# A change to a kernel

A Trainium2 kernel in Tile for eight cores. Each change is traced through the code before it is run; then its result is given, and at the end why.

## The inputs

From the reference program:

~~~python
kernel_name = 'mk_vit_tower_d1_tok_img512_r4_8ef23f'
~~~

The reference program's inputs, by name, type and shape, before any split over the cores:

~~~text
x: bfloat16 [64, 3, 224, 224]
L0_tok_conv_w: bfloat16 [768, 128]
L0_tok_conv_b: bfloat16 [128]
L0_tok_cls_token: bfloat16 [1, 1, 128]
L0_tok_pos_embed: bfloat16 [1, 197, 128]
L0_tok_ln1_w: bfloat16 [4, 128]
L0_tok_ln1_b: bfloat16 [4, 128]
L0_tok_qkv_w: bfloat16 [4, 128, 384]
L0_tok_qkv_b: bfloat16 [4, 384]
L0_tok_proj_w: bfloat16 [4, 128, 128]
L0_tok_proj_b: bfloat16 [4, 128]
L0_tok_ln2_w: bfloat16 [4, 128]
L0_tok_ln2_b: bfloat16 [4, 128]
L0_tok_fc1_w: bfloat16 [4, 128, 256]
L0_tok_fc1_b: bfloat16 [4, 256]
L0_tok_fc2_w: bfloat16 [4, 256, 128]
L0_tok_fc2_b: bfloat16 [4, 128]
L0_tok_norm_w: bfloat16 [128]
L0_tok_norm_b: bfloat16 [128]
L0_ffn_Wr: bfloat16 [128, 8]
L0_ffn_W1: bfloat16 [8, 128, 512]
L0_ffn_b1: bfloat16 [8, 512]
L0_ffn_W2: bfloat16 [8, 512, 128]
L0_ffn_b2: bfloat16 [8, 128]
~~~

## The kernel

This version passes the check below. Parts that the changes do not touch are left out, as marked.

~~~python
import numpy as np
import concourse.bass as bass
import concourse.tile as tile
from contextlib import ExitStack
from concourse import mybir
_N_CORES = 8
F32 = mybir.dt.float32
BF = mybir.dt.bfloat16
I32 = mybir.dt.int32
OP = mybir.AluOpType
AF = mybir.ActivationFunctionType
AX = mybir.AxisListType
L = 4
G = 4
GI = 2
NT = 197
NS = 198
TP = 99
TK = 4
TC = 396
TW = 400
EPS = 1e-5
def input_shard_spec():
    return {"x": (("core_a", "core_b", "hbm"), None, None, None)}
C_ME, C_MO, C_VC, C_KC, C_ID, C_PAD = 0, 1, 2, 10, 74, 202
ROUNDS = 8
C_TH = 206
C_MIN, C_ADD = C_TH + 7 * ROUNDS, C_TH + 7 * ROUNDS + 4
C_N = C_ADD + 8
D_U, D_IO, D_N = 0, 128, 192
CAP = 64
FAR = 512.0
E = 8
# ... lines 34 to 50 left out
def _constants2():
    c = np.zeros((128, D_N), np.float32)
    p = np.arange(128)
    c[:, D_U:D_U + 128] = p[:, None] < p[None, :]
    c[:, D_IO:D_IO + CAP] = np.arange(CAP)
    return c.astype(mybir.dt.np(BF))
class Ctx:
    cur = 0
class GroupPool:
    def __init__(self, c, pool, mod):
        self.c, self.pool, self.mod = c, pool, mod
    def tile(self, shape, dt, tag=None, name=None, bufs=None):
        if tag is not None:
            tag = f"{tag}_{self.c.cur % self.mod}"
        return self.pool.tile(shape, dt, tag=tag, name=name, bufs=bufs)
def normalise(c, P, h, dst, dt, tag, pool, dep):
    nc = c.nc
    o = Ctx()
    def stats():
        sm = c.small
        st = sm.tile([TP, TK, 6], F32, tag="st", name="st")
        o.mv = sm.tile([TP, TK, 2], F32, tag="mv", name="mv")
        for k in range(TK):
            nc.vector.bn_stats(out=st[:, k, :], in_=h[:, k, :])
        for k in range(TK):
            nc.vector.bn_aggr(out=o.mv[:, k, :], in_=st[:, k, :])
        o.rstd = sm.tile([TP, TK], F32, tag="rstd", name="rstd")
        o.ve = sm.tile([TP, TK], F32, tag="ve", name="ve")
        nc.vector.tensor_scalar(out=o.ve[:], in0=o.mv[:, :, 1], scalar1=EPS, scalar2=None, op0=OP.add)
    def power():
        nc.gpsimd.tensor_tensor(out=o.rstd[:], in0=o.ve[:], in1=c.mhalf[0:TP, :], op=OP.pow)
        if tag == "h":
            dst.t = h
        elif tag == "d":
            dst.t = pool.tile([128, TK, 128], dt, tag=tag, name=tag)[0:TP]
        else:
            dst.t = pool.tile([TP, TK, 128], dt, tag=tag, name=tag)
    def scale(k):
        def fn(e):
            q = nc.gpsimd if e == "POOL" else nc.vector
            q.tensor_scalar(out=dst.t[:, k, :], in0=h[:, k, :], scalar1=o.mv[:, k, 0:1], scalar2=o.rstd[:, k:k + 1], op0=OP.subtract, op1=OP.mult)
        return fn
# ... lines 93 to 95 left out
def copy_on(nc, e):
    return nc.scalar.copy if e == "ACT" else nc.vector.tensor_copy
def to_columns(c, P, y, out, deps):
    nc = c.nc
    ps = Slot()
    def pe():
        ps.t = c.mm.tile([128, TK, 100], BF, tag="mm", name="pst")
        for k in range(TK):
            nc.tensor.transpose(ps.t[:, k, 0:TP], y.t[:, k, :], c.idb[0:TP, 0:TP])
    def act(e):
        copy_on(nc, e)(out=out[:, 0:TC].rearrange("p (q k) -> p q k", k=TK), in_=ps.t[:, :, 0:TP].rearrange("p k q -> p q k"))
    a = P.add("PE", 0.6, pe, deps, acq=ps)
    return P.add({"ACT": 0.38, "DVE": 0.48}, None, act, [a], rel=ps)
def rows_matmul(c, P, h, cols, parts, deps, row=None, key=None):
    nc = c.nc
    ps = Slot()
    def pe():
        ps.t = c.mm.tile([TP, TK, 128], F32, tag="mm", name="psr")
        if row is not None:
            nc.tensor.matmul(ps.t[:], lhsT=c.first[:, 0:TP], rhs=row.unsqueeze(1).broadcast_to([128, TK, 128]), start=True, stop=False, skip_group_check=True)
        for k in range(TK):
            for q, w in enumerate(parts):
                nc.tensor.matmul(ps.t[:, k, :], lhsT=(cols if key is None else cols[key])[q][:, k:TC:TK], rhs=w, start=(row is None and k == 0 and q == 0), stop=(q == len(parts) - 1), skip_group_check=True)
    def dve():
        nc.vector.tensor_tensor(out=h[:], in0=h[:], in1=ps.t[:], op=OP.add)
    a = P.add("PE", 0.55 * len(parts) + (0.6 if row is not None else 0.1), pe, deps, acq=ps)
    return P.add("DVE", 0.6, dve, [a], rel=ps)
def load_images(c, ins):
    nc = c.nc
    x, wp, xp = ins["x"], c.wp, c.xp
    c.cst = wp.tile([128, C_N], F32, name="cst")
    nc.scalar.dma_start(out=c.cst[:], in_=nc.inline_tensor(_constants(), name="cstab")[:])
    c.raw = []
    for t in range(G):
        raw = xp.tile([84, 3584], BF, name=f"raw{t}")
# ... lines 131 to 134 left out
        if t == 0:
            c.cw = xp.tile([128, 6, 128], BF, name="cw")
            c.cb = xp.tile([1, 2, 128], BF, name="cb")
            pos = c.pos = xp.tile([TP, TK, 128], BF, name="pos")
            nc.vector.memset(pos[:], 0.0)
            nc.scalar.dma_start(out=c.cw[:], in_=ins["L0_tok_conv_w"].rearrange("(q p) d -> p q d", p=128))
            nc.scalar.dma_start(out=c.cb[:, 0, :], in_=ins["L0_tok_conv_b"][:].unsqueeze(0))
            nc.scalar.dma_start(out=c.cb[:, 1, :], in_=ins["L0_tok_cls_token"][0])
            pe = ins["L0_tok_pos_embed"][0]
            for i in range(GI):
                a, e = NS * i, NS * i + NT
                p0, p1 = -(-a // TK), e // TK
                if a % TK:
                    n = p0 * TK - a
                    nc.scalar.dma_start(out=pos[p0 - 1:p0, TK - n:TK, :], in_=pe[0:n, :].unsqueeze(0))
                nc.scalar.dma_start(out=pos[p0:p1, :, :], in_=pe[p0 * TK - a:p1 * TK - a, :].rearrange("(p k) d -> p k d", k=TK))
                if e % TK:
                    nc.scalar.dma_start(out=pos[p1:p1 + 1, 0:e - p1 * TK, :], in_=pe[p1 * TK - a:NT, :].unsqueeze(0))
            load_weights(c, ins)
    c.xt = [xp.tile([128, 6, TC], BF, name=f"xt{g}") for g in range(G)]
    c.sel = xp.tile([1, 2, TC], BF, name="sel")
# ... lines 156 to 163 left out
def embed(c, P, g, ready):
# ... lines 165 to 167 left out
    for half in range(2):
        o = Ctx()
        def perm(half=half, o=o):
            o.t = xp.tile([84, 14, 128], BF, tag=f"perm{half}", name="perm")
            nc.vector.tensor_copy(out=o.t[:].rearrange("p x (r q) -> p r x q", q=16), in_=c.raw[g][:, 1792 * half:1792 * half + 1792].rearrange("p (r x q) -> p r x q", r=8, q=16))
        pt = P.add("DVE", 0.55, perm, c.permuted[half], at=4.2 + 1.7 * g + 0.8 * half)
        c.permuted[half] = []
        for g0 in range(0, 14, 7):
            sl = Slot()
            def tr(o=o, sl=sl, g0=g0):
                sl.t = c.mm.tile([128, 7, 84], BF, tag="mm", name="psx")
                for gx in range(7):
                    nc.tensor.transpose(sl.t[:, gx, :], o.t[:, g0 + gx, :], c.idb[0:84, 0:84])
            def ev(e, half=half, g0=g0, sl=sl):
                for i in range(2):
                    base = NS * i + 1
                    src = sl.t[:].rearrange("p x (i c y) -> p i c y x", i=2, c=3)[:, i]
                    dst = xt[:, :, base:base + 196].rearrange("p (c f) (y x) -> p c f y x", f=2, x=14)[:, :, half, :, g0:g0 + 7]
                    copy_on(nc, e)(out=dst, in_=src)
# ... lines 187 to 190 left out
    def conv():
        so.t = c.mm.tile([TP, 4, 128], F32, tag="mm", name="pse")
        for k in range(TK):
            for q in range(6):
                nc.tensor.matmul(so.t[:, k, :], lhsT=xt[:, q, k:TC:TK], rhs=c.cw[:, q, :], start=(k == 0 and q == 0), stop=(q == 5), skip_group_check=True)
    def add():
        nc.vector.tensor_tensor(out=h[:], in0=so.t[:], in1=c.posb[:], op=OP.add)
    m = P.add("PE", 3.4, conv, evs, acq=so)
    return P.add("DVE", 0.6, add, [m, ready], rel=so)
def positions(c, P):
    nc = c.nc
    so = Slot()
    c.posb = c.xp.tile([TP, TK, 128], F32, name="posb")
    def mm():
        so.t = c.mm.tile([TP, 4, 128], F32, tag="mm", name="psp")
        for k in range(TK):
            for q in range(2):
                nc.tensor.matmul(so.t[:, k, :], lhsT=c.sel[:, q, k:TC:TK], rhs=c.cb[:, q, :], start=(k == 0 and q == 0), stop=(q == 1), skip_group_check=True)
    def add():
        nc.vector.tensor_tensor(out=c.posb[:], in0=so.t[:], in1=c.pos[:], op=OP.add)
    m = P.add("PE", 0.9, mm, at=6.5, acq=so)
    return P.add("DVE", 0.6, add, [m], rel=so)
def attention(c, P, g, l, dep):
    nc = c.nc
    W = c.W
    h, yt, q, ke, ko, ot = c.h[g], c.yt[g], c.q[g], c.ke[g], c.ko[g], c.ot[g]
    y = Ctx()
    yd, st = normalise(c, P, h, y, BF, "y", c.act, dep)
    ty = to_columns(c, P, y, yt, yd + list(c.wready[l][0][0:2]))
    s = {n: Slot() for n in ("q", "k", "v", "b", "c", "s", "o0", "o1", "p0", "p1")}
    T = Ctx()
# ... lines 222 to 224 left out
    def mm_q():
        s["q"].t = c.mm.tile([128, 512], F32, tag="mm", name="psq")
        nc.tensor.matmul(s["q"].t[:, 0:TC], lhsT=W.qkv[:, l, 0:128], rhs=yt[:, 0:TC], start=True, stop=True)
    def ev_q(e):
        if e == "ACT":
            nc.scalar.activation(out=q[:, 0:TC], in_=s["q"].t[:, 0:TC], func=AF.Identity, bias=W.bias[:, l:l + 1])
        else:
            nc.vector.tensor_scalar(out=q[:, 0:TC], in0=s["q"].t[:, 0:TC], scalar1=W.bias[:, l:l + 1], scalar2=None, op0=OP.add)
    def mm_k():
        s["k"].t = c.mm.tile([128, 512], F32, tag="mm", name="psk")
        nc.tensor.matmul(s["k"].t[:, 0:TC], lhsT=W.qkv[:, l, 128:256], rhs=yt[:, 0:TC], start=True, stop=True)
    def ev_k(x, col):
        def fn(e):
            if e == "ACT":
                nc.scalar.activation(out=x[:, 0:TC], in_=s["k"].t[:, 0:TC], func=AF.Copy, scale=c.cst[:, col:col + 1])
            else:
                nc.vector.tensor_scalar(out=x[:, 0:TC], in0=s["k"].t[:, 0:TC], scalar1=c.cst[:, col:col + 1], scalar2=None, op0=OP.mult)
        return fn
    def mk_kc(e_):
        q_ = nc.gpsimd if e_ == "POOL" else nc.vector
        T.kc = c.act.tile([128, GI, 64], BF, tag="kc", name="kc")
        for i in range(GI):
            for e, kx in enumerate((ke, ko)):
                q_.tensor_tensor(out=T.kc[:, i, :].rearrange("p (j e m) -> p e j m", e=2, m=8)[:, e],
                                        in0=kx[:, NS * i + 192:NS * i + 200].unsqueeze(1).broadcast_to([128, 4, 8]),
                                        in1=c.kcm[:].rearrange("p (j e m) -> p e j m", e=2, m=8)[:, e], op=OP.mult)
    def mk_yc(e_):
        q_ = nc.gpsimd if e_ == "POOL" else nc.vector
        T.yc = c.act.tile([128, GI, 8, 8], BF, tag="yc", name="yc")
        for i in range(GI):
            q_.tensor_copy(out=T.yc[:, i], in_=yt[:, NS * i + 192:NS * i + 200].unsqueeze(1).broadcast_to([128, 8, 8]))
    def mm_v():
        s["v"].t = c.mm.tile([128, GI, 128], F32, tag="mm", name="psv")
        for i in range(GI):
            nc.tensor.matmul(s["v"].t[:, i, :], lhsT=yt[:, NS * i:NS * i + 128], rhs=wv, start=(i == 0), stop=True, skip_group_check=True)
    def ev_v(e):
        copy_on(nc, e)(out=va[:, :, :, 0:16], in_=s["v"].t[:].rearrange("p i (h d) -> p i h d", d=16))
    def mm_b():
        s["b"].t = c.mm.tile([128, GI, 64], F32, tag="mm", name="psb")
        for i in range(GI):
            for e in range(2):
                nc.tensor.matmul(s["b"].t[64 * e:64 * e + 64, i, :], lhsT=yt[:, NS * i + 128:NS * i + 192], rhs=wvp[:, e], start=(i == 0), stop=True, skip_group_check=True)
    def ev_b(q_):
        for e in range(2):
            copy_on(nc, q_)(out=vb[64 * e:64 * e + 64, :, :, e, 0:16], in_=s["b"].t[64 * e:64 * e + 64].rearrange("p i (j d) -> p i j d", d=16))
    def mm_c():
        s["c"].t = c.mm.tile([128, 128], F32, tag="mm", name="psc")
        for i in range(GI):
            nc.tensor.matmul(s["c"].t[64 * i:64 * i + 64, :], lhsT=T.yc[:, i].rearrange("p h m -> p (h m)"), rhs=wv, start=True, stop=True, skip_group_check=True)
    def ev_c():
        nc.vector.tensor_tensor(out=vc[:, 0, :, 0:16], in0=s["c"].t[:].rearrange("p (h d) -> p h d", d=16),
                                in1=c.cst[:, C_VC:C_VC + 8].unsqueeze(2).broadcast_to([128, 8, 16]), op=OP.mult)
    def mm_s():
        s["s"].t = c.mm.tile([128, NS], F32, tag="mm", name="pss")
        for i in range(GI):
            if c.safe:
                nc.tensor.matmul(s["s"].t[64 * i:64 * i + 64, :], lhsT=c.heads8[:], rhs=T.mt[i][:], start=True, stop=False, skip_group_check=True)
            nc.tensor.matmul(s["s"].t[64 * i:64 * i + 64, :], lhsT=T.kc[:, i, :], rhs=q[:, NS * i:NS * i + NS], start=not c.safe, stop=True, skip_group_check=True)
    def ex_s():
        T.pc = c.pp.tile([128, NS], BF, tag="pc", name="pc")
        nc.scalar.activation(out=T.pc[:], in_=s["s"].t[:], func=AF.Exp, scale=0.25)
    def new_S(S):
        S.t = [c.mm.tile([128, 512], F32, tag="mm", name="S") for b in range(2)]
    def mm_pb(S, jj):
        def fn():
            new_S(S)
            if c.safe:
                bias_pb(S, jj)
            for i in range(GI):
                for e, kx in enumerate((ke, ko)):
                    for b in range(2):
                        j = 2 * jj + b
                        nc.tensor.matmul(S.t[b][64 * e:64 * e + 64, NS * i:NS * i + NS], lhsT=kx[32 * j:32 * j + 32, NS * i + 128:NS * i + 192],
                                         rhs=q[32 * j:32 * j + 32, NS * i:NS * i + NS], start=not c.safe, stop=True, skip_group_check=True)
        return fn
    def mm_pa(S, i, jj):
        def fn():
            new_S(S)
            if c.safe:
                bias_pa(S, i, jj)
            for e, kx in enumerate((ke, ko)):
                for b in range(2):
                    j = 2 * jj + b
                    nc.tensor.matmul(S.t[b][:, NS * e:NS * e + NS], lhsT=kx[32 * j:32 * j + 32, NS * i:NS * i + 128],
                                     rhs=q[32 * j:32 * j + 32, NS * i:NS * i + NS], start=not c.safe, stop=True, skip_group_check=True)
        return fn
    def ex(S, store, key, tag):
        def fn():
            store[key] = c.pp.tile([128, 2, 396], BF, tag=tag, name=tag, bufs=2 if tag == "pb" else 3)
            for b in range(2):
                nc.scalar.activation(out=store[key][:, b], in_=S.t[b][:, 0:396], func=AF.Exp, scale=0.25)
        return fn
    pb, pa = {}, {}
    def pv(i):
        def fn():
            O = s[f"o{i}"].t = c.mm.tile([128, 2, 136], F32, tag="mm", name="O")
            r = 64 * i
            for n, n0 in enumerate((0, 70)):
                nc.tensor.matmul(O[:, n, :], lhsT=T.pc[r:r + 64, n0:n0 + 128], rhs=vc[r:r + 64, 0].rearrange("p h d -> p (h d)"), start=True, stop=False, skip_group_check=True)
                for hh in range(8):
                    j, e = hh // 2, hh % 2
                    nc.tensor.matmul(O[:, n, 17 * hh:17 * hh + 17], lhsT=pa[i, j // 2][:, j % 2, NS * e + n0:NS * e + n0 + 128], rhs=va[:, i, hh, :], start=False, stop=False, skip_group_check=True)
                for j in range(4):
                    nc.tensor.matmul(O[:, n, 34 * j:34 * j + 34], lhsT=pb[j // 2][:, j % 2, NS * i + n0:NS * i + n0 + 128], rhs=vb[:, i, j].rearrange("p e d -> p (e d)"), start=False, stop=True, skip_group_check=True)
        return fn
    on = {}
    def norm_o(i):
        def fn():
            O = s[f"o{i}"].t
            R = c.rall[:, l, GI * g + i]
            nc.vector.reciprocal(R, O[:].rearrange("p s (h d) -> p s h d", d=17)[:, :, :, 16])
            on[i] = c.act.tile([128, 2, 128], BF, tag=f"on{i}", name="on")
            nc.vector.tensor_tensor(out=on[i][:].rearrange("p s (h d) -> p (s h) d", d=16), in0=O[:].rearrange("p s (h d) -> p (s h) d", d=17)[:, :, 0:16],
                                    in1=R.rearrange("p s h -> p (s h)").unsqueeze(2).broadcast_to([128, 16, 16]), op=OP.mult)
        return fn
    def tr_o(i):
        def fn():
            t = s[f"p{i}"].t = c.mm.tile([128, NS], BF, tag="mm", name="pso")
            for n, n0 in enumerate((0, 70)):
                nc.tensor.transpose(t[:, n0:n0 + 128], on[i][:, n, :], c.idb[:])
        return fn
    def ev_o(i):
        def fn(e):
            copy_on(nc, e)(out=ot[:, NS * i:NS * i + NS], in_=s[f"p{i}"].t[:])
        return fn
    def bias_pb(S, jj):
        for b in range(2):
            for i in range(GI):
                for e in range(2):
                    nc.tensor.matmul(S.t[b][64 * e:64 * e + 64, NS * i:NS * i + NS], lhsT=c.heads[:, 2 * (2 * jj + b) + e, 0:64], rhs=T.mt[i][:], start=True, stop=False, skip_group_check=True)
    def bias_pa(S, i, jj):
        for b in range(2):
            for e in range(2):
                nc.tensor.matmul(S.t[b][:, NS * e:NS * e + NS], lhsT=c.heads[:, 2 * (2 * jj + b) + e, :], rhs=T.mt[i][:], start=True, stop=False, skip_group_check=True)
    def maxima(i, h2, S):
        def pe():
            S.t = [c.mm.tile([128, 512], F32, tag="mm", name="smax") for n in range(2)]
            for n, n0 in enumerate((0, 70)):
                for e, kx in enumerate((ke, ko)):
                    nc.tensor.matmul(S.t[n][:, NS * e:NS * e + NS], lhsT=q[32 * h2:32 * h2 + 32, NS * i + n0:NS * i + n0 + 128], rhs=kx[32 * h2:32 * h2 + 32, NS * i:NS * i + NS], start=True, stop=True, skip_group_check=True)
        def dve():
            if h2 == 0:
                T.mx[i] = c.act.tile([128, 2, 8], F32, tag=f"mx{i}", name="mx")
            for n in range(2):
                nc.vector.tensor_reduce(out=T.mx[i][:, n, 2 * h2:2 * h2 + 2], in_=S.t[n][:, 0:2 * NS].rearrange("p (e n) -> p e n", e=2)[:, :, 0:NT], axis=AX.X, op=OP.max)
        return pe, dve
    def neg(i):
        def fn():
            T.mn[i] = c.act.tile([128, 2, 8], BF, tag=f"mn{i}", name="mn")
            nc.vector.tensor_scalar(out=T.mn[i][:], in0=T.mx[i][:], scalar1=-1.0, scalar2=None, op0=OP.mult)
        return fn
    def mtr(i, S):
        def pe():
            S.t = c.mm.tile([8, NS], BF, tag="mm", name="mtr")
            for n, n0 in enumerate((0, 70)):
                nc.tensor.transpose(S.t[:, n0:n0 + 128], T.mn[i][:, n, :], c.idb[:])
        def dve():
            T.mt[i] = c.act.tile([8, NS], BF, tag=f"mt{i}", name="mt")
            nc.vector.tensor_copy(out=T.mt[i][:], in_=S.t[:])
        return pe, dve
    A = P.add
    kq = A("PE", 0.33, mm_k, [ty], acq=s["k"])
    qq = A("PE", 0.33, mm_q, [ty], acq=s["q"])
    k2 = A({"ACT": 0.48, "DVE": 0.54}, None, ev_k(ke, C_ME), [kq])
    k1 = A({"ACT": 0.48, "DVE": 0.54}, None, ev_k(ko, C_MO), [kq])
    k3 = A("PE", 0.0, lambda: None, [k1, k2], rel=s["k"])
    qe = A({"ACT": 0.48, "DVE": 0.54}, None, ev_q, [qq], rel=s["q"])
    yc = A({"POOL": 0.36, "DVE": 0.25}, None, mk_yc, [ty])
    kc = A({"POOL": 0.95, "DVE": 0.45}, None, mk_kc, [k1, k2])
    vq = A("PE", 0.37, mm_v, [ty], acq=s["v"])
    bq = A("PE", 0.35, mm_b, [ty], acq=s["b"])
    safe = []
    if c.safe:
        T.mx, T.mn, T.mt = {}, {}, {}
        for i in range(GI):
            prev = None
            for h2 in range(4):
                S = Slot(2)
                f1, f2 = maxima(i, h2, S)
                prev = A("DVE", 1.0, f2, [A("PE", 0.7, f1, [k1, k2, qe], acq=S), prev], rel=S)
            S = Slot()
# ... lines 406 to 408 left out
    for jj in range(2):
        S = Slot(2)
# ... lines 411 to 419 left out
    for i in range(GI):
        Pd = []
        for jj in range(2):
            S = Slot(2)
# ... lines 424 to 432 left out
def mlp(c, P, gs, l, deps):
    nc = c.nc
    W = c.W
    S, hid, ms = {}, {}, []
    for g, dep in zip(gs, deps):
        P.g = g
        y = Ctx()
        S[g] = Slot(2)
        yd, st = normalise(c, P, c.h[g], y, BF, "y", c.act, dep)
        ty = to_columns(c, P, y, c.yt[g], yd + list(c.wready[l][1][0:2]))
        def fc1(g=g):
            S[g].t = [c.mm.tile([128, 512], F32, tag="mm", name="S") for b in range(2)]
            for f in range(2):
                nc.tensor.matmul(S[g].t[f][:, 0:TC], lhsT=W.fc1[:, l, 128 * f:128 * f + 128], rhs=c.yt[g][:, 0:TC], start=True, stop=True)
        ms.append(P.add("PE", 0.77, fc1, [ty], acq=S[g]))
    def gelu(g):
        def fn():
            hid[g] = []
            for f in range(2):
                z = c.act.tile([128, TC], BF, tag=f"hid{f}", name=f"hid{f}")
                nc.scalar.activation(out=z[:], in_=S[g].t[f][:, 0:TC], func=AF.Gelu, bias=W.bias[:, 8 + 2 * l + f:9 + 2 * l + f])
                hid[g].append(z)
        return fn
    out, prev = [], None
    for g, m in zip(gs, ms):
        P.g = g
# ... lines 459 to 461 left out
def load_weights(c, ins):
    nc = c.nc
    W = c.W = Ctx()
    wp = c.wp
    T = "L0_tok_"
    W.qkv = wp.tile([128, L, 384], BF, name="wqkv")
    W.proj = wp.tile([128, L, 128], BF, name="wproj")
    W.fc1 = wp.tile([128, L, 256], BF, name="wfc1")
    W.fc2 = wp.tile([128, L, 2, 128], BF, name="wfc2")
    W.rowb = wp.tile([128, 8, 128], BF, name="rowb")
    nc.gpsimd.memset(W.rowb[:], 0.0)
    vr = W.vrows = wp.tile([32, 128], BF, name="vrows")
# ... lines 474 to 482 left out
    q.dma_start(out=W.proj[:], in_=ins[T + "proj_w"].rearrange("l p d -> p l d"))
    q.dma_start(out=W.rowb[0:1, 0:4, :], in_=ins[T + "proj_b"][:, :].unsqueeze(0))
    q.dma_start(out=W.rowb[0:1, 4:8, :], in_=ins[T + "fc2_b"][:, :].unsqueeze(0))
    q.dma_start(out=W.fc2[:], in_=ins[T + "fc2_w"].rearrange("l (f p) d -> p l f d", f=2))
def prepare_weights(c, P):
    nc, W, wp = c.nc, c.W, c.wp
    c.idb = wp.tile([128, 128], BF, name="idb")
    c.kcm = wp.tile([128, 64], BF, name="kcm")
    c.mhalf = wp.tile([128, TK], F32, name="mhalf")
    nc.vector.memset(c.mhalf[:], -0.5)
    c.ones = wp.tile([128, 128], BF, name="ones")
    nc.vector.memset(c.ones[:], 1.0)
    c.first = wp.tile([128, 128], BF, name="first")
    nc.vector.memset(c.first[:], 0.0)
    nc.vector.memset(c.first[0:1, :], 1.0)
    W.vec = wp.tile([128, 32], F32, name="wvec")
    vb = wp.tile([128, 32], BF, name="wvecb")
    W.bias = wp.tile([128, 16], F32, name="wbias")
    bv = wp.tile([128, 4], BF, name="wbv")
    s = [Slot() for _ in range(5)]
    def ident():
        nc.vector.tensor_copy(out=c.idb[:], in_=c.cst[:, C_ID:C_ID + 128])
        nc.vector.tensor_copy(out=c.kcm[:], in_=c.cst[:, C_KC:C_KC + 64])
    def tr():
        s[0].t = c.mm.tile([128, 32], BF, tag="mm", name="psw")
        nc.tensor.transpose(s[0].t[:], W.vrows[:], c.idb[0:32, 0:32])
    def ev():
        nc.vector.tensor_copy(out=W.vec[:], in_=s[0].t[:])
        nc.vector.tensor_copy(out=vb[:], in_=s[0].t[:])
    def biases():
        pb = s[1].t = c.mm.tile([128, 16], F32, tag="mm", name="pswb")
        for l in range(L):
            for j, (w, n) in enumerate(((W.qkv[:, l, 0:128], 4), (W.qkv[:, l, 256:384], 4), (W.fc1[:, l, 0:128], 12), (W.fc1[:, l, 128:256], 12))):
                col = (l, 4 + l, 8 + 2 * l, 9 + 2 * l)[j]
                nc.tensor.matmul(pb[:, col:col + 1], lhsT=w, rhs=vb[:, n + l:n + l + 1], start=True, stop=True, skip_group_check=True)
    def ev_biases():
        nc.vector.tensor_tensor(out=W.bias[:], in0=s[1].t[:], in1=W.vec[:, 16:32], op=OP.add)
        nc.vector.tensor_copy(out=bv[:], in_=W.bias[:, 4:8])
    def project():
        s[2].t = c.mm.tile([1, 4, 128], F32, tag="mm", name="pswr")
        for l in range(L):
            nc.tensor.matmul(s[2].t[:, l, :], lhsT=bv[:, l:l + 1], rhs=W.proj[:, l, :], start=True, stop=True, skip_group_check=True)
    def ev_project():
        nc.vector.tensor_tensor(out=W.rowb[0:1, 0:4, :], in0=W.rowb[0:1, 0:4, :], in1=s[2].t[:], op=OP.add)
    def fold(l, w, col):
        def fn():
            nc.vector.tensor_scalar(out=w[:, l, :], in0=w[:, l, :], scalar1=W.vec[:, col + l:col + l + 1], scalar2=None, op0=OP.mult)
        return fn
    A = P.add
# ... lines 532 to 542 left out
def setup_state(c):
    nc, st = c.nc, c.st
    def per_group(name, shape, dt):
        return [st.tile(shape, dt, name=f"{name}{g}") for g in range(G)]
# ... lines 547 to 555 left out
    c.rall = st.tile([128, L, 8, 2, 8], F32, name="rall")
# ... lines 557 to 566 left out
    def __init__(self, n=1):
        self.n, self.t = n, None
# ... lines 569 to 571 left out
    def __init__(self, c, banks):
        self.c, self.banks, self.tasks, self.g, self.ready = c, banks, [], 0, 0.0
    def add(self, eng, dur, fn, deps=(), acq=None, rel=None, tab=None, at=0.0):
        t = Task()
        t.alts = eng if isinstance(eng, dict) else {eng: dur}
        t.eng, t.dur, t.fn, t.acq, t.rel, t.tab, t.g = None, min(t.alts.values()), fn, acq, rel, tab, self.g
        t.deps = [d for d in deps if d is not None]
        t.at, t.users, t.left, t.end, t.i = at, [], len(t.deps), None, len(self.tasks)
        for d in t.deps:
            d.users.append(t)
        self.tasks.append(t)
        return t
# ... lines 584 to 644 left out
    def run(self, bias):
        done = self.order(bias)
        c, last, credit = self.c, 0.0, 0.0
        with c.tc.manual_schedule():
            for t in done:
                c.cur = t.g
                if t.eng == "PE":
                    credit = min(credit + (t.start - last) * FILL, FILL_MAX)
                    while credit >= FILL_DUR:
                        c.nc.tensor.matmul(c.junk[:, 0:FILL_N], lhsT=c.idle[:, 0:128], rhs=c.idle[:, 0:FILL_N], start=True, stop=True, skip_group_check=True)
                        credit -= FILL_DUR
                    last = t.end
                t.fn(t.eng) if len(t.alts) > 1 else t.fn()
LAT = 0.19
PE_SPEED = 0.65
FILL, FILL_N, FILL_DUR, FILL_MAX = 0.8, 256, 0.13, 3.0
TABLE = 6.0
WEIGHT = {"POOL": 1.0, "DVE": 2.0, "ACT": 1.5}
def check_sums(c, P):
    nc = c.nc
    S, T = Slot(), Ctx()
    r = c.rall[:].rearrange("p l i s h -> p (l i s h)")
    n = L * G * GI * 16
    T.c = c.wp.tile([128, 2], F32, name="ok")
    T.n = c.wp.tile([1, 2], F32, name="okn")
    c.unsafe = c.wp.tile([1, 1], I32, name="unsafe")
    def count(j, bound, op):
        def fn():
            junk = c.wp.tile([128, n], BF, name=f"okj{j}")
            nc.vector.tensor_scalar(out=junk[:], in0=r, scalar1=bound, scalar2=0.0, op0=op, op1=OP.add, accum_out=T.c[:, j:j + 1])
        return fn
    def total():
        S.t = c.mm.tile([1, 2], F32, tag="mm", name="okt")
        nc.tensor.matmul(S.t[:], lhsT=c.ones32[:, 0:1], rhs=T.c[:], start=True, stop=True)
    def flag():
        nc.vector.tensor_copy(out=T.n[:], in_=S.t[:])
        nc.vector.tensor_tensor(out=T.n[:, 0:1], in0=T.n[:, 0:1], in1=T.n[:, 1:2], op=OP.add)
        nc.vector.tensor_scalar(out=c.unsafe[:], in0=T.n[:, 0:1], scalar1=256.0 * n - 0.5, scalar2=None, op0=OP.is_lt)
    a = P.add("DVE", 0.7, count(0, float(np.exp(-60.0)), OP.is_ge), c.normed)
    b = P.add("DVE", 0.7, count(1, float(np.exp(40.0)), OP.is_le), c.normed)
    t = P.add("PE", 0.3, total, [a, b], acq=S)
    P.add("DVE", 0.4, flag, [t], rel=S)
def layers(c, P, gs):
    d = {}
    for g in gs:
        P.g = g
        d[g] = embed(c, P, g, c.positions)
    for l in range(L):
        for g in gs:
            P.g = g
            d[g] = attention(c, P, g, l, d[g])
        d = dict(zip(gs, mlp(c, P, gs, l, [d[g] for g in gs])))
    if c.stop == "tower":
        return
    for g in gs:
        P.g = g
        logits(c, P, g, final_attention(c, P, g, d[g]))
PAIRS = ((0, 1), (2, 3))
LEAD = (0, 0.28, 1.03, 1.38)
BIAS = 6.0
PSB, PSM = 7, 1
def final_attention(c, P, g, dep):
    nc = c.nc
    h, xt, x2 = c.h[g], c.yt[g], c.q[g]
    y, y2, T = Ctx(), Ctx(), Ctx()
    yd, st = normalise(c, P, h, y, F32, "h", None, dep)
    def affine_w(e):
        (nc.gpsimd if e == "POOL" else nc.vector).tensor_tensor(out=h[:], in0=h[:], in1=c.nw[:, 0, :].unsqueeze(1).broadcast_to([TP, TK, 128]), op=OP.mult)
    def affine_b(e):
        (nc.gpsimd if e == "POOL" else nc.vector).tensor_tensor(out=h[:], in0=h[:], in1=c.nw[:, 1, :].unsqueeze(1).broadcast_to([TP, TK, 128]), op=OP.add)
    af = P.add({"POOL": 1.22, "DVE": 0.6}, None, affine_b, [P.add({"POOL": 1.22, "DVE": 0.6}, None, affine_w, yd)])
    yd, st = normalise(c, P, h, y2, BF, "y", c.act, af)
    ty = to_columns(c, P, y2, xt, yd)
    sx, sp = Slot(), Slot()
    def double():
        nc.vector.tensor_scalar(out=x2[:, 0:TC], in0=xt[:, 0:TC], scalar1=-2.0, scalar2=None, op0=OP.mult)
    def square():
        T.sq = c.fin.tile([128, TC], F32, tag="sq", name="sq")
        nc.scalar.activation(out=T.sq[:], in_=xt[:, 0:TC], func=AF.Square)
    KT = ((0, 128), (128, NT - 128))
    def tokens():
        sx.t = c.mm.tile([128, GI, 2, 128], BF, tag="mm", name="psx")
        for u in range(GI):
            for t, (n0, n) in enumerate(KT):
                nc.tensor.transpose(sx.t[0:n, u, t, :], xt[:, NS * u + n0:NS * u + n0 + n], c.idb[:])
    def values():
        T.xv = c.fin.tile([128, GI, 2, 129], BF, tag="xv", name="xv")
        nc.gpsimd.memset(T.xv[:, :, :, 128:129], 1.0)
    def ev_values(t):
        n = KT[t][1]
        def fn(e):
            copy_on(nc, e)(out=T.xv[0:n, :, t, 0:128], in_=sx.t[0:n, :, t, :])
        return fn
    def norms():
        sp.t = c.mm.tile([128, GI, 2], F32, tag="mm", name="pssq")
        for u in range(GI):
            for t, (n0, n) in enumerate(KT):
                nc.tensor.matmul(sp.t[0:n, u, t:t + 1], lhsT=T.sq[:, NS * u + n0:NS * u + n0 + n], rhs=c.ones32[:, 0:1], start=True, stop=True, skip_group_check=True)
    def ev_norms():
        T.sc = c.small.tile([128, GI, 2], F32, tag="sc", name="sc")
        for t, (n0, n) in enumerate(KT):
            nc.vector.tensor_copy(out=T.sc[0:n, :, t], in_=sp.t[0:n, :, t])
    A = P.add
# ... lines 748 to 758 left out
    for u in range(GI):
        S, so, st = Slot(2), Slot(), Slot()
        X = Ctx()
        def gram(u=u, S=S):
            S.t = [c.mm.tile([128, 512], F32, tag="mm", name="S") for t in range(2)]
            for t, (n0, n) in enumerate(KT):
                nc.tensor.matmul(S.t[t][0:n, 0:NS], lhsT=x2[:, NS * u + n0:NS * u + n0 + n], rhs=xt[:, NS * u:NS * u + NS], start=True, stop=False, skip_group_check=True)
                nc.tensor.matmul(S.t[t][0:n, 0:NS], lhsT=c.ones32[:, 0:n], rhs=T.sq[:, NS * u:NS * u + NS], start=False, stop=True, skip_group_check=True)
        def expo(u=u, S=S, X=X):
            X.d = c.fin.tile([128, TK, 128], F32, tag="d", name="d").rearrange("p k d -> p (k d)")[:, 0:2 * NS].rearrange("p (t n) -> p t n", t=2)
            X.e = c.fin.tile([128, 2, NS], BF, tag="e", name="e")
            for t, (n0, n) in enumerate(KT):
                nc.scalar.activation(out=X.d[0:n, t, :], in_=S.t[t][0:n, 0:NS], func=AF.Relu, bias=T.sc[0:n, u, t:t + 1])
            for t, (n0, n) in enumerate(KT):
                nc.scalar.activation(out=X.d[0:n, t, :], in_=X.d[0:n, t, :], func=AF.Exp, scale=-1.0)
            for t, (n0, n) in enumerate(KT):
                nc.scalar.activation(out=X.e[0:n, t, :], in_=X.d[0:n, t, :], func=AF.Exp, bias=c.mone[0:n, :])
        def pv(u=u, so=so, X=X):
            so.t = c.mm.tile([128, 2, 129], F32, tag="mm", name="O")
            for s in range(2):
                for t, (n0, n) in enumerate(KT):
                    nc.tensor.matmul(so.t[:, s, :], lhsT=X.e[0:n, t, 70 * s:70 * s + 128], rhs=T.xv[0:n, u, t, :], start=(t == 0), stop=(t == 1), skip_group_check=True)
        def norm_o(so=so, X=X):
            R = c.small.tile([128, 2], F32, tag="R2", name="R2")
            nc.vector.reciprocal(R[:], so.t[:, :, 128])
            X.on = c.act.tile([128, 2, 128], BF, tag="on", name="on")
            nc.vector.tensor_tensor(out=X.on[:], in0=so.t[:, :, 0:128], in1=R[:].unsqueeze(2).broadcast_to([128, 2, 128]), op=OP.mult)
        def tr(st=st, X=X):
            st.t = c.mm.tile([128, NS], BF, tag="mm", name="pso")
            for s in range(2):
                nc.tensor.transpose(st.t[:, 70 * s:70 * s + 128], X.on[:, s, :], c.idb[:])
        def ev(e, u=u, st=st):
            copy_on(nc, e)(out=c.ot[g][:, NS * u:NS * u + NS], in_=st.t[:])
# ... lines 792 to 796 left out
        outs.append(A({"ACT": 0.22, "DVE": 0.17}, None, ev, [t], rel=st))
    return rows_matmul(c, P, h, [c.ot[g]], [c.idb[:]], outs)
def logits(c, P, g, dep):
    nc = c.nc
    y, sf, sl = Ctx(), Slot(), Slot()
    T = Ctx()
    yd, _ = normalise(c, P, c.h[g], y, F32, "d", c.fin, dep)
    def copy():
        nc.gpsimd.tensor_copy(out=c.xb[g][:], in_=y.t)
    def transpose():
        sf.t = c.mm.tile([128, TK, 100], F32, tag="mm", name="psf")
        for k in range(TK):
            nc.tensor.transpose(sf.t[:, k, 0:TP], y.t[:, k, :], c.id32[0:TP, 0:TP])
    def columns(e):
        T.x = c.fin.tile([128, TC], F32, tag="sq", name="x32")
        copy_on(nc, e)(out=T.x[:].rearrange("p (q k) -> p q k", k=TK), in_=sf.t[:, :, 0:TP].rearrange("p k q -> p q k"))
    def router():
        sl.t = c.mm.tile([TP, TK, 8], F32, tag="mm", name="psl")
        for k in range(TK):
            nc.tensor.matmul(sl.t[:, k, :], lhsT=T.x[:, k:TC:TK], rhs=c.wr[:], start=True, stop=True, skip_group_check=True)
    def keep():
        nc.vector.tensor_tensor(out=c.ltok[:, :, TK * g:TK * g + TK], in0=sl.t[:].rearrange("p k e -> p e k"), in1=c.padb[:].unsqueeze(1).broadcast_to([TP, 8, TK]), op=OP.add)
    A = P.add
    cp = A("POOL", 0.6, copy, yd)
# ... lines 821 to 824 left out
def warm(c, n):
    for _ in range(n):
        c.nc.tensor.matmul(c.junk[:, 0:FILL_N], lhsT=c.idle[:, 0:128], rhs=c.idle[:, 0:FILL_N], start=True, stop=True, skip_group_check=True)
def select(c, ins):
    nc = c.nc
    v = nc.vector
    NTL = G * TK
    N = 8 * NTL
    def one(shape, name, dt=F32):
        return c.sel.tile(shape, dt, name=name)
    def exchange(out, in_, j, **kind):
        n = c.cc.remote_dma_broadcast_einops(out, in_, remote_sem=c.cc.sems[j], **kind)
        c.cc.wait_inc(c.cc.sems[j], n, acquire=[out])
# ... lines 838 to 844 left out
    pb1 = c.mm.tile([128, 32], BF, tag="mm", name="pb1")
    nc.tensor.transpose(pb1[:], c.b1r[:], c.idb[0:32, 0:32])
    c.b1 = one([128, 32], "b1")
    v.tensor_copy(out=c.b1[:], in_=pb1[:])
# ... lines 849 to 852 left out
    v.tensor_tensor(out=low[:].rearrange("p (t k) -> p t k", k=TK), in0=ev[:].rearrange("p (t k) -> p t k", k=TK),
                    in1=c.cst[0:TP, C_MIN:C_MIN + TK].unsqueeze(1).broadcast_to([TP, N // TK, TK]), op=OP.max)
    v.tensor_reduce(out=ext[:, 1:2], in_=low[:], axis=AX.X, op=OP.min)
    v.tensor_scalar(out=ext[:, 1:2], in0=ext[:, 1:2], scalar1=-1.0, scalar2=None, op0=OP.mult)
    pe = c.mm.tile([2, TP], F32, tag="mm", name="pext")
# ... lines 858 to 862 left out
    pb = c.mm.tile([128, 2], F32, tag="mm", name="pextb")
# ... lines 864 to 881 left out
    for r in range(ROUNDS):
        cnt = c.small.tile([TP, 7], BF, tag="cnt", name="cnt")
# ... lines 884 to 886 left out
        cnt2 = c.small.tile([TP, 3], F32, tag="cnt2", name="cnt2")
        for j in range(4, 7):
            nc.scalar.activation(out=junk[:, j, :], in_=ev[:], func=AF.Sign, scale=-1.0, bias=u[0:TP, j:j + 1], accum_out=cnt2[:, j - 4:j - 3])
        pc = c.mm.tile([128, 7], F32, tag="mm", name="pcnt")
# ... lines 891 to 893 left out
        if r == 0:
            pz = c.mm.tile([128, 1], F32, tag="mm", name="pz")
# ... lines 896 to 898 left out
        if r + 1 < ROUNDS:
            w = c.small.tile([128, 7], F32, tag="wn", name="wn")
            v.tensor_scalar(out=w[:], in0=th[:, r + 1, :], scalar1=lo[:], scalar2=None, op0=OP.add)
        fl = c.small.tile([128, 7], F32, tag="fl", name="fl")
        nn = c.small.tile([128, 1], F32, tag="nn", name="nn")
        v.tensor_scalar(out=fl[:], in0=pc[:], scalar1=1023.5, scalar2=0.0, op0=OP.is_ge, op1=OP.add, accum_out=nn[:])
        step = th[:, r, 0:1]
        if r + 1 < ROUNDS:
            u = c.small.tile([128, 7], F32, tag="un", name="un")
            v.scalar_tensor_tensor(out=u[:], in0=step.broadcast_to([128, 7]), scalar=nn[:], in1=w[:], op0=OP.mult, op1=OP.add)
            lo2 = c.small.tile([128, 1], F32, tag="lo", name="lo")
        else:
# ... lines 911 to 917 left out
    def bc(j):
        return every[0:TP, :, j:j + 1].broadcast_to([TP, 8, NTL])
    m = one([TP, 8, NTL], "m")
    mb = one([TP, 8, NTL], "mb", BF)
    v.tensor_tensor(out=mb[:], in0=c.ltok[:], in1=bc(0), op=OP.is_ge)
    warm(c, 14)
    ps = c.mm.tile([TP, 8, G, TK], F32, tag="mm", name="pslot")
# ... lines 925 to 932 left out
    pn = c.mm.tile([128, 8, G], F32, tag="mm", name="pn")
# ... lines 934 to 937 left out
    c.wb = one([TP, NTL, 8, 2], "wb", BF)
    nc.gpsimd.tensor_tensor(out=c.wb[:].rearrange("p t e two -> p e t two"), in0=w[:].unsqueeze(3).broadcast_to([TP, 8, NTL, 2]), in1=m[:].unsqueeze(3).broadcast_to([TP, 8, NTL, 2]), op=OP.mult)
    c.slot = one([TP, 8, NTL], "slot")
    v.scalar_tensor_tensor(out=c.slot[:], in0=mb[:], scalar=-FAR, in1=ps[:].rearrange("p e g k -> p e (g k)"), op0=OP.mult, op1=OP.add)
    c.most = one([128, 4], "most")
    v.tensor_reduce(out=c.most[:], in_=pn[:].rearrange("p e g -> p g e"), axis=AX.X, op=OP.max)
def experts(c, P, gs, rnd, sl, add):
    nc = c.nc
    A = P.add
    Gm, Gw, T = {}, {}, Ctx()
    xe, gw = [], {}
    def halved(t):
        return t.rearrange("p e (s two) -> p e s two", two=2)
    def spread(t):
        return t.unsqueeze(2).broadcast_to([TP, 8, CAP // 2, 2])
    def pick(u, g, k):
        def fn():
            if k == 0:
                Gm[u] = c.moe.tile([TP, TK, 8, CAP], BF, tag="G", name="G", bufs=4)
            nc.vector.tensor_tensor(out=halved(Gm[u][:, k]), in0=c.io, in1=spread(sl[:, TK * g + k]), op=OP.is_equal)
        return fn
    def weigh(u, g, k):
        def fn(e):
            if k == 0:
                Gw[u] = c.moe.tile([TP, TK, 8, CAP], BF, tag="Gw", name="Gw", bufs=4)
            (nc.gpsimd if e == "POOL" else nc.vector).tensor_tensor(out=halved(Gw[u][:, k]), in0=halved(Gm[u][:, k]), in1=spread(c.wb[:, TK * g + k]), op=OP.mult)
        return fn
    def gather(u, g, k, X):
        def fn():
            if k == 0:
                X.t = c.mm.tile([128, 8, CAP], F32, tag="mm", name="X")
            nc.tensor.matmul(X.t[:], lhsT=c.xb[g][:, k, :], rhs=Gm[u][:, k], start=(k == 0), stop=(k == TK - 1))
        return fn
    def keep(u, X):
        def fn(e):
            if u == 0:
                T.xs = c.moe.tile([128, 8, 2, CAP], BF, tag="xs", name="xs")
            copy_on(nc, e)(out=T.xs[:, :, u, :], in_=X.t[:])
        return fn
# ... lines 977 to 985 left out
    def hidden(e, H):
        def fn():
            H.t = c.mm.tile([128, 4, 128], F32, tag="mm", name="H")
            for f in range(4):
                nc.tensor.matmul(H.t[:, f, :], lhsT=c.w1[:, e, 128 * f:128 * f + 128], rhs=T.xs[:, e].rearrange("p u s -> p (u s)"), start=(f == 0), stop=True, skip_group_check=True)
        return fn
    def gelu(e, H):
        def fn():
            hd[e] = c.moe.tile([128, 4, 128], BF, tag="hd", name="hd", bufs=16)
            for f in range(4):
                nc.scalar.activation(out=hd[e][:, f], in_=H.t[:, f], func=AF.Gelu, bias=c.b1[:, 4 * e + f:4 * e + f + 1])
        return fn
    def turn(u, j, S):
        def fn():
            S.t = c.mm.tile([128, TK, 100], BF, tag="mm", name="gt")
            for k in range(TK):
                nc.tensor.transpose(S.t[:, k, 0:TP], Gw[u][:, k, 2 * j:2 * j + 2].rearrange("p e s -> p (e s)"), c.idb[0:TP, 0:TP])
        return fn
    def turned(u, j, S):
        def fn(q):
            if u + j == 0:
                T.gts = c.moe.tile([128, 2, 4, TK, 100], BF, tag="gts", name="gts")
            copy_on(nc, q)(out=T.gts[:, u, j, :, 0:TP], in_=S.t[:, :, 0:TP])
        return fn
    def output(e, Y):
        def fn():
            if e % 4 == 0:
                Y.t = c.mm.tile([128, 4, 128], F32, tag="mm", name="Y")
                nc.tensor.matmul(Y.t[:], lhsT=c.first[:], rhs=c.b2[:, e:e + 4, :], start=True, stop=False, skip_group_check=True)
            for f in range(4):
                nc.tensor.matmul(Y.t[:, e % 4, :], lhsT=hd[e][:, f, :], rhs=c.w2w[:, e, f, :], start=False, stop=(f == 3), skip_group_check=True)
        return fn
    def kept(u, r, h, Y):
        def fn(q):
            if u + r + h == 0:
                T.ys = c.moe.tile([128, 2, 4, 128], BF, tag="ys", name="ys")
            copy_on(nc, q)(out=T.ys[64 * r:64 * r + 64, u, 2 * h:2 * h + 2], in_=Y.t[64 * u:64 * u + 64, r:4:2])
        return fn
    def scatter(u, h, S):
        def fn():
            if h == 0:
                S.t = c.mm.tile([TP, TK, 128], F32, tag="mm", name="A")
            for j in range(2 * h, 2 * h + 2):
                for k in range(TK):
                    nc.tensor.matmul(S.t[:, k, :], lhsT=T.gts[:, u, j, k, 0:TP], rhs=T.ys[:, u, j, :], start=(j == 0 and k == 0), stop=(j == 3), skip_group_check=True)
        return fn
    turns, yk, prev, pt, alloc = {}, {}, None, None, None
    for e in range(8):
        H = Slot()
        h = A("PE", 0.42, hidden(e, H), xe, acq=H)
        a = A("ACT", 1.0, gelu(e, H), [h], rel=H)
        if e % 4 == 0:
            Y = Slot()
# ... lines 1039 to 1046 left out
    for j in range(4):
        for u in range(2):
            S = Slot()
            t = A("PE", 0.4, turn(u, j, S), [gw[u]], acq=S)
            pt = turns[u, j] = A({"DVE": 0.3, "ACT": 0.4}, None, turned(u, j, S), [t, pt], rel=S)
    for u, g in enumerate(gs):
        S = Slot()
# ... lines 1054 to 1056 left out
def ship(c, g, outs):
    nc, ob = c.nc, c.ob[g]
    n = c.cc.remote_dma_broadcast_einops(ob[:], c.og[g][:].rearrange("p k d -> p (k d)"), remote_sem=c.cc.sems[g], repeat="R p f -> S p R f")
    c.cc.wait_inc(c.cc.sems[g], n, acquire=[ob[:]])
    o = outs[0][:, :, :].rearrange("(r i) n d -> i r (n d)", r=8)
    o0, o1 = o[2 * g], o[2 * g + 1]
    q = nc.sync
    q.dma_start(out=o0[:, 0:196 * 128].rearrange("r (p f) -> p r f", f=512), in_=ob[0:49, :, :])
    q.dma_start(out=o1[:, 2 * 128:194 * 128].rearrange("r (p f) -> p r f", f=512), in_=ob[50:98, :, :])
    q.dma_start(out=o0[:, 196 * 128:].unsqueeze(0), in_=ob[49:50, :, 0:128])
    q.dma_start(out=o1[:, 0:256].unsqueeze(0), in_=ob[49:50, :, 256:512])
    q.dma_start(out=o1[:, 194 * 128:].unsqueeze(0), in_=ob[98:99, :, 0:384])
def load_expert_weights(c, ins):
    nc, wp = c.nc, c.wp
    F = "L0_ffn_"
    q = nc.sync
    c.b1r = wp.tile([32, 128], BF, name="b1r")
    c.b2 = wp.tile([128, E, 128], BF, name="b2")
    nc.gpsimd.memset(c.b2[:], 0.0)
    wrb = wp.tile([128, 8], BF, name="wrb")
    c.wr = wp.tile([128, 8], F32, name="wr")
    nwb = wp.tile([TP, 2, 128], BF, name="nwb")
    q.dma_start(out=c.b1r[:], in_=ins[F + "b1"].rearrange("e (f p) -> (e f) p", p=128))
    q.dma_start(out=c.b2[0:1], in_=ins[F + "b2"][:, :].unsqueeze(0))
    q.dma_start(out=wrb[:], in_=ins[F + "Wr"][:, :])
    q.dma_start(out=nwb[:, 0, :], in_=ins["L0_tok_norm_w"][:].unsqueeze(0).broadcast_to([TP, 128]))
    q.dma_start(out=nwb[:, 1, :], in_=ins["L0_tok_norm_b"][:].unsqueeze(0).broadcast_to([TP, 128]))
    g = nc.gpsimd
    c.nw = wp.tile([TP, 2, 128], F32, name="nw")
# ... lines 1086 to 1088 left out
    c.ones32 = wp.tile([128, 128], F32, name="ones32")
    g.memset(c.ones32[:], 1.0)
    c.mone = wp.tile([128, 1], F32, name="mone")
# ... lines 1092 to 1094 left out
    c.xb = [st.tile([TP, TK, 128], BF, name=f"xb{i}") for i in range(G)]
    c.ltok = st.tile([TP, 8, G * TK], F32, name="ltok")
    c.og = [st.tile([TP, TK, 128], BF, name=f"og{i}") for i in range(G)]
def load_expert_matrices(c, ins):
    nc = c.nc
    c.cst2 = c.sel.tile([128, D_N], BF, name="cst2")
    c.w1 = c.sel.tile([128, E, 512], BF, name="w1")
    c.w2w = c.sel.tile([128, E, 4, 128], BF, name="w2w")
# ... lines 1103 to 1105 left out
    c.ub = c.cst2[:, D_U:D_U + 128]
    c.io = c.cst2[0:TP, D_IO:D_IO + CAP].rearrange("p (s two) -> p s two", two=2).unsqueeze(1).broadcast_to([TP, 8, CAP // 2, 2])
    nc.sync.dma_start(out=c.w1[:], in_=ins["L0_ffn_W1"].rearrange("e p f -> p e f"))
    for e in range(E):
        nc.sync.dma_start(out=c.w2w[:, e], in_=ins["L0_ffn_W2"][e].rearrange("(f p) d -> p f d", p=128))
def moe(c, outs):
# ... lines 1112 to 1114 left out
    def add(g, a):
        nc.vector.tensor_tensor(out=c.og[g][:], in0=c.h[g][:], in1=a, op=OP.add)
        ship(c, g, outs)
    def more(g, a):
        nc.vector.tensor_tensor(out=c.h[g][:], in0=c.h[g][:], in1=a, op=OP.add)
    def handle(rnd, fn):
        sl = c.moe.tile([TP, G * TK, 8, 2], BF, tag=f"sl{min(rnd, 1)}", name="sl")
        nc.vector.tensor_scalar(out=sl[:].rearrange("p t e two -> p e t two"), in0=c.slot[:].unsqueeze(3).broadcast_to([TP, 8, G * TK, 2]), scalar1=FAR - CAP * rnd, scalar2=200.0, op0=OP.add, op1=OP.min)
        P = Plan(c, 7)
        for i, gs in enumerate(PAIRS):
            P.g = 2 * i
            experts(c, P, gs, rnd, sl, fn)
        P.run(8.0)
    every = c.sel.tile([128, 8, 4], F32, name="counts")
    with tc.collective(replica_groups=groups, shared_outs=ob + [every[:]], sems=G + 1) as c.cc:
        n = c.cc.remote_dma_broadcast_einops(every[:], c.most[:], remote_sem=c.cc.sems[G], repeat="R p f -> S p R f")
        c.cc.wait_inc(c.cc.sems[G], n, acquire=[every[:]])
        handle(0, add)
    over = c.sel.tile([1, 1], I32, name="over")
    most = c.sel.tile([1, 1], F32, name="most1")
    nc.vector.tensor_reduce(out=most[:], in_=every[0:1], axis=AX.XY, op=OP.max)
    nc.vector.tensor_scalar(out=over[:], in0=most[:], scalar1=CAP + 0.5, scalar2=None, op0=OP.is_gt)
    with tc.If(nc.values_load(over[0:1, 0:1], min_val=0, max_val=1) > 0, preferred_fallthrough_block=False):
        for rnd in range(1, -(-TC // CAP)):
            handle(rnd, more)
        with tc.collective(replica_groups=groups, shared_outs=ob, sems=G) as c.cc:
            handle(0, add)
def recompute(c):
    nc = c.nc
    c.heads = c.wp.tile([8, 8, 128], BF, name="heads")
    c.heads8 = c.wp.tile([8, 64], BF, name="heads8")
    nc.vector.tensor_copy(out=c.heads[:], in_=c.idb[0:8, 0:8].unsqueeze(2).broadcast_to([8, 8, 128]))
    nc.vector.tensor_copy(out=c.heads8[:].rearrange("p (h m) -> p h m", m=8), in_=c.idb[0:8, 0:8].unsqueeze(2).broadcast_to([8, 8, 8]))
    P = Plan(c, 7)
    c.safe, c.positions, c.ident, c.permuted = True, None, None, [[], []]
    c.wready = [((None,) * 3, (None,) * 3)] * L
    for gs in PAIRS:
        layers(c, P, gs)
    P.run(BIAS)
def kernel(tc, ins, outs, debug=None, stage=None):
    nc = tc.nc
    c = Ctx()
    c.nc, c.tc = nc, tc
    def mark(g, name):
        if debug is not None and stage == name:
            nc.sync.dma_start(out=debug[g], in_=c.h[g][:])
    c.mark = mark
    PS = bass.MemoryType.PSUM
    with tc.tile_pool(name="wp", bufs=1) as c.wp, tc.tile_pool(name="st", bufs=1) as c.st, \
            tc.tile_pool(name="small", bufs=2) as small, \
            tc.tile_pool(name="mm", bufs=PSB, space=PS) as mm, tc.tile_pool(name="junk", bufs=1, space=PS) as junk:
        c.junk = junk.tile([128, 512], F32, name="junk")
        c.idle = c.wp.tile([128, 512], BF, name="idle")
# ... lines 1168 to 1172 left out
        if outs[0] is not None:
            c.ev = c.wp.tile([TP, 8 * G * TK], F32, name="ev")
            c.every = c.wp.tile([128, 8, 4], F32, name="every")
            c.cc = cc.enter_context(tc.collective(replica_groups=groups, shared_outs=[c.ev[:], c.every[:]], sems=2))
        with tc.tile_pool(name="xp", bufs=1) as c.xp:
# ... lines 1178 to 1180 left out
            with tc.tile_pool(name="act", bufs=1) as act, tc.tile_pool(name="pp", bufs=1) as pp, \
                    tc.tile_pool(name="fin", bufs=1) as fin:
                c.act, c.pp, c.fin = (GroupPool(c, q, G) for q in (act, pp, fin))
                c.stop = stage
                P = Plan(c, 7)
# ... lines 1186 to 1193 left out
                if outs[0] is not None or stage == "safe":
                    with tc.If(nc.values_load(c.unsafe[0:1, 0:1], min_val=0, max_val=1) > 0, preferred_fallthrough_block=False):
                        recompute(c)
                for g in range(G):
                    mark(g, stage)
        if outs[0] is not None:
            with tc.tile_pool(name="sel", bufs=1, reuse_waits="tile") as c.sel, tc.tile_pool(name="moe", bufs=2, reuse_waits="tile") as c.moe:
# ... lines 1201 to 1203 left out
                c.ob = [c.sel.tile([TP, 8, 512], BF, name=f"ob{i}") for i in range(G)]
                moe(c, outs)
~~~

## The check

Each version is built for the chip and then run in the instruction-level simulator with its race detector on. The run must end, and the outputs must be finite and agree with the reference within bounds. A version can fail by a data race, a semaphore race, a deadlock, NaN or inf, wrong values, a read of memory that it has not written, or a refusal by the build. The simulator fills memory that was never written with NaN and refuses most reads of bytes that still belong to an earlier tile. Tile gives a tile its slot at its first write; tiles of one tag take their slots in the order in which the code first writes them, while other ready work may be reordered; a deadlock over slots is found when the kernel is built. The race detector takes semaphore waits and drains, with what follows from them, as order. Queue order serves between TensorE's matmuls and transposes, except in the row-tile case below; on another engine it does not order a compute instruction's write after an earlier compute instruction's read, whatever the distance. It also counts as data races, when nothing orders them, two engines on one PSUM bank and 32-partition quadrant, reads included; two matmuls from different row tiles of one tiling mode into one bank and quadrant; and two Pool instructions in which different Q7 cores both read or both write the same 16 partitions, the cores being counted from each operand's start partition. A wait on an engine's compute instruction covers its earlier compute instructions. Most reads of SBUF or PSUM bytes last written under another tensor's name are refused, padding included.

## Change 1, to the kernel above

~~~diff
--- before.py
+++ after.py
@@ -679,7 +679,7 @@
     def flag():
         nc.vector.tensor_copy(out=T.n[:], in_=S.t[:])
         nc.vector.tensor_tensor(out=T.n[:, 0:1], in0=T.n[:, 0:1], in1=T.n[:, 1:2], op=OP.add)
-        nc.vector.tensor_scalar(out=c.unsafe[:], in0=T.n[:, 0:1], scalar1=256.0 * n - 0.5, scalar2=None, op0=OP.is_lt)
+        nc.vector.tensor_scalar(out=c.unsafe[:], in0=T.n[:, 0:1], scalar1=256.0 * n + 0.5, scalar2=None, op0=OP.is_lt)
     a = P.add("DVE", 0.7, count(0, float(np.exp(-60.0)), OP.is_ge), c.normed)
     b = P.add("DVE", 0.7, count(1, float(np.exp(40.0)), OP.is_le), c.normed)
     t = P.add("PE", 0.3, total, [a, b], acq=S)
~~~

### Trace

1. The diff has one hunk, in `flag()` of `check_sums`. The immediate compared with `T.n[:, 0:1]` goes from `256.0 * n - 0.5` to `256.0 * n + 0.5`. The output is still `c.unsafe`, a [1, 1] int32 in `wp`. No tile, tag, bank, semaphore or shape changes.

2. What can `T.n` hold? `n = L * G * GI * 16` = 4·4·2·16 = 512. `c.rall` is [128, 4, 8, 2, 8], so 512 values per partition. Each `count` adds up ones, at most 512 per partition. `total()` sums 128 partitions with `c.ones32`, so at most 65536 per column. `flag()` adds both columns: at most 131072 = 256·512.

3. The old bound 131071.5 makes `is_lt` true only if some reciprocal leaves the range. The new bound is 131072.5, exact in fp32. A clean run has 131072 < 131072.5, so 1 is written; any lower count also gives 1. `c.unsafe` is therefore 1 on every run.

4. Is the instruction still legal? Same VectorE `tensor_scalar`, same SBUF operands, another fp32 immediate. Nothing changes for the build, and `values_load(..., max_val=1)` still receives a value in range.

5. Consequence: `with tc.If(nc.values_load(c.unsafe[0:1, 0:1], ...) > 0` now enters `recompute(c)` always. It was already built, so space and slot order are as before. What is new is that it executes, with `c.safe` True.

6. Are its inputs still alive? `xp`, `act`, `pp` and `fin` are open at the `If`; `c.raw`, `c.xt` and `c.posb` are single tiles of `xp`. `embed` ends with `out=h[:], in0=so.t[:], in1=c.posb[:]`, which rewrites `h` whole rather than adding to it. `c.heads` and `c.heads8` are written from `c.idb` before use. The inputs seen here hold; `embed` is partly left out.

7. Which matmuls run only when safe? `maxima` first: for a given `h2`, all four use rows `32 * h2:32 * h2 + 32`, one row tile, so its banks see one row tile each. `mm_s`: `c.heads8[:]` has 8 rows, `T.kc` has 128, which is another tiling mode. Neither is the listed row-tile conflict.

8. `mm_pa` with i = 0, jj = 0: `bias_pa` issues, for b = 0 and 1 and e = 0 and 1, `lhsT=c.heads[:, 2 * (2 * jj + b) + e, :]`. `c.heads` is [8, 8, 128] at partition 0, so K = 8 lies in row strip 0, with 128 output columns. Then scores use `kx[32 * j:32 * j + 32, ...]`, j = 2·jj + b, also 128 output columns. For b = 0, j = 0: row tile 0, as the bias. For b = 1, j = 1: row tile 32, into `S.t[1]`, where the bias from row tile 0 has just been written.

9. Does something order these two? Between them come only other bias and score matmuls of the same function; filler is issued between tasks, not inside `fn`. Their inputs come from DVE or ACT, and those of the scores (`q`, `ke`, `ko`) were already waited for by `maxima`, so no wait separates bias from score. The Trainium skill on PSUM states that different row tiles may not access one bank at once, and that software must synchronise them. Tile gives two TensorE instructions queue order only, which does not serve across row tiles. In the normal path each `b` has its own bank for its own `j`, so the conflict does not arise there.

10. Last trip, jj = 1: j = 2 and 3, row tiles 64 and 96, both differ from 0. `mm_pb`: bias `[:, 0:64]` into partitions 64e, scores also 64 columns wide, the same mode. With jj = 0, b = 1 the rows are again 0 against 32, in the same quadrants. The conflict occurs in three of four j. The `A(...)` calls for these functions are left out, but nothing else printed builds the scores for `pa` and `pb`.

11. Are the sums right as well? In `bias_pa`, bank b receives e = 0 at columns 0..197 with `start=True`, then e = 1 at 198..395 with `start=True`. By the Trainium skill on PSUM, the second clears the bits of the whole bank in those quadrants. The score for e = 0 with `start=False` then overwrites, and its bias is lost. In `bias_pb`, i = 1 likewise clears i = 0. So `pa` and `pb` parts of one softmax can carry different factors. Values stay finite; the size depends on the maxima.

12. Ranking: the forced branch is certain. The row-tile conflict in `mm_pb`/`mm_pa` occurs on any schedule and comes before any output is compared; the lost bias is a second, value-level fault. The forecast is a data race on a PSUM bank, with wrong values behind it. The remaining doubt is the left-out task lines.

Verdict before the run: it fails with a data race (chance of passing: 20 in 100).

### Result

The version failed with a data race.

~~~text
concourse.bass_interp.WorkerRaceCondition: Worker process crashed during simulation: 1 (exit code 1), 2 (exit code 1), 3 (exit code 1), 4 (exit code 1), 5 (exit code 1), 6 (exit code 1), 7 (exit code 1), 8 (exit code 1)
Worker 1 raised bass_rust.PsumBankConflict: PSUM bank conflict (core 0): PE WRITE(S_6247) and the earlier PE WRITE(S_6247) both use PSUM bank 1, partitions 0-31, and nothing orders them: the earlier instruction is PE instruction #6265 and engine PE is only synchronized with PE instructions through #6237. PSUM collision: two Tensor Engine matmuls from different row tiles (stationary operands at SBUF partitions 0 and 32, tiling mode 32x64) write the same PSUM bank quadrant (partitions 0-63 and 0-63) without ordering. The PE array runs different row tiles of one tiling mode concurrently; on trn2  [cut]
Prior Instruction I-6254 :  PE Matmult out=[dt.float32@S_6247_set+198:[[512, 64], [1, 198]]] in=[dt.bfloat16@mt_6210_set:[[198, 8], [1, 198]], dt.bfloat16@heads_5498_set+256:[[1024, 8], [1, 64]]] start_tensor_calc=True stop_tensor_calc=False tile_size=(32, 64) tile_position=(0, 0) ldweights=False  layer=timed_kernel
Current Instruction I-6257 :  PE Matmult out=[dt.float32@S_6247_set:[[512, 64], [1, 198]]] in=[dt.bfloat16@q0_193_set+12800:[[400, 32], [1, 198]], dt.bfloat16@ke0_197_set+12928:[[400, 32], [1, 64]]] start_tensor_calc=False stop_tensor_calc=True tile_size=(32, 64) tile_position=(32, 0) ldweights=False  layer=timed_kernel
Prior Instruction Traceback:
File "kernel.py", line 1196, in kernel
recompute(c)
File "kernel.py", line 1153, in recompute
P.run(BIAS)
File "kernel.py", line 657, in run
t.fn(t.eng) if len(t.alts) > 1 else t.fn()
File "kernel.py", line 292, in fn
bias_pb(S, jj)
~~~

## Trying a fix

Step 10 found this in `mm_pb`: I-6254 is `bias_pb` at position (0, 0), I-6257 the score at (32, 0), both 32x64, in PSUM bank 1. The message is cut after trn2. Bias operands spanning 128 rows leave that mode; step 11's extra `start=True` needs mending too.

~~~diff
--- before.py
+++ after.py
@@ -279,5 +279,5 @@
         for i in range(GI):
             if c.safe:
-                nc.tensor.matmul(s["s"].t[64 * i:64 * i + 64, :], lhsT=c.heads8[:], rhs=T.mt[i][:], start=True, stop=False, skip_group_check=True)
+                nc.tensor.matmul(s["s"].t[64 * i:64 * i + 64, :], lhsT=c.heads8[:], rhs=T.mt[i][0:8, :], start=True, stop=False, skip_group_check=True)
             nc.tensor.matmul(s["s"].t[64 * i:64 * i + 64, :], lhsT=T.kc[:, i, :], rhs=q[:, NS * i:NS * i + NS], start=not c.safe, stop=True, skip_group_check=True)
     def ex_s():
@@ -352,9 +352,9 @@
             for i in range(GI):
                 for e in range(2):
-                    nc.tensor.matmul(S.t[b][64 * e:64 * e + 64, NS * i:NS * i + NS], lhsT=c.heads[:, 2 * (2 * jj + b) + e, 0:64], rhs=T.mt[i][:], start=True, stop=False, skip_group_check=True)
+                    nc.tensor.matmul(S.t[b][64 * e:64 * e + 64, NS * i:NS * i + NS], lhsT=c.heads[:, 2 * (2 * jj + b) + e, 0:64], rhs=T.mt[i][:], start=(i == 0), stop=False, skip_group_check=True)
     def bias_pa(S, i, jj):
         for b in range(2):
             for e in range(2):
-                nc.tensor.matmul(S.t[b][:, NS * e:NS * e + NS], lhsT=c.heads[:, 2 * (2 * jj + b) + e, :], rhs=T.mt[i][:], start=True, stop=False, skip_group_check=True)
+                nc.tensor.matmul(S.t[b][:, NS * e:NS * e + NS], lhsT=c.heads[:, 2 * (2 * jj + b) + e, :], rhs=T.mt[i][:], start=(e == 0), stop=False, skip_group_check=True)
     def maxima(i, h2, S):
         def pe():
@@ -380,6 +380,7 @@
                 nc.tensor.transpose(S.t[:, n0:n0 + 128], T.mn[i][:, n, :], c.idb[:])
         def dve():
-            T.mt[i] = c.act.tile([8, NS], BF, tag=f"mt{i}", name="mt")
-            nc.vector.tensor_copy(out=T.mt[i][:], in_=S.t[:])
+            T.mt[i] = c.act.tile([128, NS], BF, tag=f"mt{i}", name="mt")
+            nc.vector.memset(T.mt[i][:], 0.0)
+            nc.vector.tensor_copy(out=T.mt[i][0:8, :], in_=S.t[:])
         return pe, dve
     A = P.add
@@ -1142,7 +1143,8 @@
 def recompute(c):
     nc = c.nc
-    c.heads = c.wp.tile([8, 8, 128], BF, name="heads")
+    c.heads = c.wp.tile([128, 8, 128], BF, name="heads")
+    nc.vector.memset(c.heads[:], 0.0)
     c.heads8 = c.wp.tile([8, 64], BF, name="heads8")
-    nc.vector.tensor_copy(out=c.heads[:], in_=c.idb[0:8, 0:8].unsqueeze(2).broadcast_to([8, 8, 128]))
+    nc.vector.tensor_copy(out=c.heads[0:8], in_=c.idb[0:8, 0:8].unsqueeze(2).broadcast_to([8, 8, 128]))
     nc.vector.tensor_copy(out=c.heads8[:].rearrange("p (h m) -> p h m", m=8), in_=c.idb[0:8, 0:8].unsqueeze(2).broadcast_to([8, 8, 8]))
     P = Plan(c, 7)
~~~

Zero rows 8 to 127 add nothing to the bias product, and its 128-row mode shares no row-tile mode with the 32-row scores. Bytes per partition stay 2048 for `heads` and 396 for each `mt`. One clearing start per bank and quadrant keeps both halves' bits, so scores add to every bias. The risk is another race or a value error in recompute code that is left out or that the first race hid; passing is likelier than not. Chance of passing: 73 in 100.

The patched version passed the check.

The run confirms, in the simulator and not on a chip, that `recompute(c)` runs with the 128-row bias and gives outputs within bounds. The patch cures the row-tile conflict and keeps the change whole; what it adds is VectorE `memset` work on `heads` and each `mt`, and bias operands of 128 rows. The lines that make `start` depend on `i` and `e` follow step 11, but no run tested them alone, so their need is not proven.

## Why change 1 failed

The deciding rule, in the message and the Trainium skill on PSUM, is that TensorE queue order does not serve across row tiles of one tiling mode on one bank and quadrant.

Before the change the same lines stood behind a branch not taken on these inputs, where a clean count of 131072 is above 131071.5.

It is a fault on a chip too: the skill measured error 1004 for such writes at four or more fp32 columns, and these have 198.

The trace in hindsight. Steps 8 and 9 decided it, with step 10 for the pair that was reported first. The failing result settles that the branch executes (steps 3 and 5). Step 6 rested partly on the left-out lines of `embed`, and step 10 on left-out `A(...)` calls; the traceback shows `bias_pb` called from a task of `P.run(BIAS)`, and the patched version ran the branch to the end.

The second fault of step 11 never showed in a run, because the race ended the failing one first. The patched version mends it together with the race, so how far the outputs would have moved is not known.

To carry over. When a change to a threshold makes a fallback branch execute, check the branch's matmuls as new code: for each accumulation in one PSUM bank, compare the start partitions and row counts of all stationary operands, and count the `start=True` flags per bank and quadrant.
